# Reordering how feature groups pass through the transpose banks, and moving the one-hot preparation for the next tile into the Gram phase

A Trainium2 kernel in raw Bass, reviewed for correctness before it was run.

## The reference

~~~python
import numpy as np
import jax
import jax.numpy as jnp
def _softmax(x, axis=-1):
    return jax.nn.softmax(x, axis=axis)
def _gelu(x):
    return jax.nn.gelu(x, approximate=True)
def _silu(x):
    return jax.nn.silu(x)
def _sigmoid(x):
    return jax.nn.sigmoid(x)
def _layernorm(x, axis=-1, eps=1e-05):
    m = jnp.mean(x, axis=axis, keepdims=True)
    v = jnp.var(x, axis=axis, keepdims=True)
    return (x - m) / jnp.sqrt(v + eps)
def _scatter_add(tgt, idx, src, axis=0):
    return tgt.at[idx].add(src)
def _segment_sum(src, seg, n):
    return jax.ops.segment_sum(src, seg, n)
kernel_name = 'mk_dlrm_tower_d1_rec_r8_bd556e'
def setup_inputs(seed: int=0):
    np.random.seed(seed)
    _w = jnp.asarray
    def _rec_inputs():
        import jax
        import jax.numpy as jnp
        _tk = jax.random.key(seed)
        ids = jnp.stack([jax.random.randint(jax.random.fold_in(_tk, 200 + f), (512,), 0, v, jnp.int32) for f, v in enumerate([1250, 1000, 1250, 125000, 12500, 12500, 12500, 1250, 1000, 1000, 1000, 1250, 12500, 12500, 12500, 12500, 1250, 12500, 1000, 1000, 1000, 1250, 1000, 1250, 1250, 1000])], axis=1)
        tbl_0 = 0.05 * jax.random.normal(jax.random.fold_in(_tk, 500 + 0), (1250, 128), jnp.float32)
        tbl_1 = 0.05 * jax.random.normal(jax.random.fold_in(_tk, 500 + 1), (1000, 128), jnp.float32)
        tbl_2 = 0.05 * jax.random.normal(jax.random.fold_in(_tk, 500 + 2), (1250, 128), jnp.float32)
        tbl_3 = 0.05 * jax.random.normal(jax.random.fold_in(_tk, 500 + 3), (125000, 128), jnp.float32)
        tbl_4 = 0.05 * jax.random.normal(jax.random.fold_in(_tk, 500 + 4), (12500, 128), jnp.float32)
        tbl_5 = 0.05 * jax.random.normal(jax.random.fold_in(_tk, 500 + 5), (12500, 128), jnp.float32)
        tbl_6 = 0.05 * jax.random.normal(jax.random.fold_in(_tk, 500 + 6), (12500, 128), jnp.float32)
        tbl_7 = 0.05 * jax.random.normal(jax.random.fold_in(_tk, 500 + 7), (1250, 128), jnp.float32)
        tbl_8 = 0.05 * jax.random.normal(jax.random.fold_in(_tk, 500 + 8), (1000, 128), jnp.float32)
        tbl_9 = 0.05 * jax.random.normal(jax.random.fold_in(_tk, 500 + 9), (1000, 128), jnp.float32)
        tbl_10 = 0.05 * jax.random.normal(jax.random.fold_in(_tk, 500 + 10), (1000, 128), jnp.float32)
        tbl_11 = 0.05 * jax.random.normal(jax.random.fold_in(_tk, 500 + 11), (1250, 128), jnp.float32)
        tbl_12 = 0.05 * jax.random.normal(jax.random.fold_in(_tk, 500 + 12), (12500, 128), jnp.float32)
        tbl_13 = 0.05 * jax.random.normal(jax.random.fold_in(_tk, 500 + 13), (12500, 128), jnp.float32)
        tbl_14 = 0.05 * jax.random.normal(jax.random.fold_in(_tk, 500 + 14), (12500, 128), jnp.float32)
        tbl_15 = 0.05 * jax.random.normal(jax.random.fold_in(_tk, 500 + 15), (12500, 128), jnp.float32)
        tbl_16 = 0.05 * jax.random.normal(jax.random.fold_in(_tk, 500 + 16), (1250, 128), jnp.float32)
        tbl_17 = 0.05 * jax.random.normal(jax.random.fold_in(_tk, 500 + 17), (12500, 128), jnp.float32)
        tbl_18 = 0.05 * jax.random.normal(jax.random.fold_in(_tk, 500 + 18), (1000, 128), jnp.float32)
        tbl_19 = 0.05 * jax.random.normal(jax.random.fold_in(_tk, 500 + 19), (1000, 128), jnp.float32)
        tbl_20 = 0.05 * jax.random.normal(jax.random.fold_in(_tk, 500 + 20), (1000, 128), jnp.float32)
        tbl_21 = 0.05 * jax.random.normal(jax.random.fold_in(_tk, 500 + 21), (1250, 128), jnp.float32)
        tbl_22 = 0.05 * jax.random.normal(jax.random.fold_in(_tk, 500 + 22), (1000, 128), jnp.float32)
        tbl_23 = 0.05 * jax.random.normal(jax.random.fold_in(_tk, 500 + 23), (1250, 128), jnp.float32)
        tbl_24 = 0.05 * jax.random.normal(jax.random.fold_in(_tk, 500 + 24), (1250, 128), jnp.float32)
        tbl_25 = 0.05 * jax.random.normal(jax.random.fold_in(_tk, 500 + 25), (1000, 128), jnp.float32)
        _rk = jax.random.fold_in(_tk, 7)
        r_dense_x = -0.000514642 + 1.00011 * jax.random.normal(jax.random.fold_in(_rk, 101), (512, 128), jnp.float32)
        W_top1 = 0.0456912 * jax.random.normal(jax.random.fold_in(_tk, 801), (479, 512), jnp.float32)
        W_top2 = 0.0441942 * jax.random.normal(jax.random.fold_in(_tk, 802), (512, 256), jnp.float32)
        W_top3 = 0.0625 * jax.random.normal(jax.random.fold_in(_tk, 803), (256, 1), jnp.float32)
        b_top1 = jnp.zeros((512,), jnp.float32)
        b_top2 = jnp.zeros((256,), jnp.float32)
        return (r_dense_x, ids, tbl_0, tbl_1, tbl_2, tbl_3, tbl_4, tbl_5, tbl_6, tbl_7, tbl_8, tbl_9, tbl_10, tbl_11, tbl_12, tbl_13, tbl_14, tbl_15, tbl_16, tbl_17, tbl_18, tbl_19, tbl_20, tbl_21, tbl_22, tbl_23, tbl_24, tbl_25, W_top1, b_top1, W_top2, b_top2, W_top3)
    r_dense_x, ids, tbl_0, tbl_1, tbl_2, tbl_3, tbl_4, tbl_5, tbl_6, tbl_7, tbl_8, tbl_9, tbl_10, tbl_11, tbl_12, tbl_13, tbl_14, tbl_15, tbl_16, tbl_17, tbl_18, tbl_19, tbl_20, tbl_21, tbl_22, tbl_23, tbl_24, tbl_25, W_top1, b_top1, W_top2, b_top2, W_top3 = _rec_inputs()
    def _L0_rec_setup():
        import jax, jax.numpy as jnp
        import numpy as np
        F = 26
        D = 128
        B = 2048
        _TRIU_I, _TRIU_J = np.triu_indices(F + 1, k=1)
        _TRIU_I = jnp.asarray(_TRIU_I)
        _TRIU_J = jnp.asarray(_TRIU_J)
        key = jax.random.key(seed)
        k1, k2 = jax.random.split(key)
        sparse_x = jax.random.normal(k1, (B, F, D), dtype=jnp.float32)
        dense_x = jax.random.normal(k2, (B, D), dtype=jnp.float32)
        return {'sparse_x': sparse_x, 'dense_x': dense_x}
    _L0_rec_all = _L0_rec_setup()
    _L0_rec_in = {k: v for k, v in _L0_rec_all.items() if k in ()}
    del _L0_rec_all
    return {'r_dense_x': r_dense_x, 'ids': ids, 'tbl_0': tbl_0, 'tbl_1': tbl_1, 'tbl_2': tbl_2, 'tbl_3': tbl_3, 'tbl_4': tbl_4, 'tbl_5': tbl_5, 'tbl_6': tbl_6, 'tbl_7': tbl_7, 'tbl_8': tbl_8, 'tbl_9': tbl_9, 'tbl_10': tbl_10, 'tbl_11': tbl_11, 'tbl_12': tbl_12, 'tbl_13': tbl_13, 'tbl_14': tbl_14, 'tbl_15': tbl_15, 'tbl_16': tbl_16, 'tbl_17': tbl_17, 'tbl_18': tbl_18, 'tbl_19': tbl_19, 'tbl_20': tbl_20, 'tbl_21': tbl_21, 'tbl_22': tbl_22, 'tbl_23': tbl_23, 'tbl_24': tbl_24, 'tbl_25': tbl_25, 'W_top1': W_top1, 'b_top1': b_top1, 'W_top2': W_top2, 'b_top2': b_top2, 'W_top3': W_top3}
def reference(r_dense_x, ids, tbl_0, tbl_1, tbl_2, tbl_3, tbl_4, tbl_5, tbl_6, tbl_7, tbl_8, tbl_9, tbl_10, tbl_11, tbl_12, tbl_13, tbl_14, tbl_15, tbl_16, tbl_17, tbl_18, tbl_19, tbl_20, tbl_21, tbl_22, tbl_23, tbl_24, tbl_25, W_top1, b_top1, W_top2, b_top2, W_top3):
    import jax
    import jax.numpy as jnp
    def _L0_rec_ref(sparse_x, dense_x):
        import jax, jax.numpy as jnp
        import numpy as np
        F = 26
        D = 128
        B = 2048
        _TRIU_I, _TRIU_J = np.triu_indices(F + 1, k=1)
        _TRIU_I = jnp.asarray(_TRIU_I)
        _TRIU_J = jnp.asarray(_TRIU_J)
        combined = jnp.concatenate([sparse_x, dense_x[:, None, :]], axis=1)
        interact = jnp.einsum('bfd,bgd->bfg', combined, combined)
        return interact[:, _TRIU_I, _TRIU_J]
    e = jnp.stack([tbl_0[ids[:, 0]], tbl_1[ids[:, 1]], tbl_2[ids[:, 2]], tbl_3[ids[:, 3]], tbl_4[ids[:, 4]], tbl_5[ids[:, 5]], tbl_6[ids[:, 6]], tbl_7[ids[:, 7]], tbl_8[ids[:, 8]], tbl_9[ids[:, 9]], tbl_10[ids[:, 10]], tbl_11[ids[:, 11]], tbl_12[ids[:, 12]], tbl_13[ids[:, 13]], tbl_14[ids[:, 14]], tbl_15[ids[:, 15]], tbl_16[ids[:, 16]], tbl_17[ids[:, 17]], tbl_18[ids[:, 18]], tbl_19[ids[:, 19]], tbl_20[ids[:, 20]], tbl_21[ids[:, 21]], tbl_22[ids[:, 22]], tbl_23[ids[:, 23]], tbl_24[ids[:, 24]], tbl_25[ids[:, 25]]], axis=1)
    z = _L0_rec_ref(e, r_dense_x)
    z = z.reshape(z.shape[0], -1)
    h = jnp.concatenate([z, r_dense_x], axis=1)
    h = jnp.maximum(h @ W_top1 + b_top1, 0.0)
    h = jnp.maximum(h @ W_top2 + b_top2, 0.0)
    y = h @ W_top3
    return y
_drawn_inputs = setup_inputs
def setup_inputs(seed=0):
    import zlib
    import numpy as np
    out = dict(_drawn_inputs(seed))
    spreads = {'b_top1': (0.0, 0.1), 'b_top2': (0.0, 0.1)}
    factors = {}
    for name, (base, spread) in spreads.items():
        noise = np.random.default_rng([zlib.crc32(name.encode()), seed]).standard_normal(out[name].shape)
        drawn = base * np.exp(spread * noise) if base else spread * noise
        out[name] = jnp.asarray(drawn.astype(out[name].dtype))
    for name, factor in factors.items():
        out[name] = (out[name] * factor).astype(out[name].dtype)
    return out
~~~

## The kernel before

This version passed the check below.

~~~python
from contextlib import ExitStack
import concourse.bass as bass
from concourse import mybir
F32 = mybir.dt.float32
I32 = mybir.dt.int32
U32 = mybir.dt.uint32
F32R = mybir.dt.float32r
HIGH_BITS = 0xFFFFF000
ALU = mybir.AluOpType
ACT = mybir.ActivationFunctionType
P = 128
BATCH = 512
TILES = BATCH // P
FEATURES = 26
DIM = 128
SLOTS = FEATURES + 1
N1, N2 = 512, 256
C1, C2 = N1 // P, N2 // P
ONEHOT = [1, 8, 9, 10, 18]
ROWS = 1000
RP = 125
RC = ROWS // RP
K = len(ONEHOT)
GATHERED = [f for f in range(FEATURES) if f not in ONEHOT]
SLOT_OF = ONEHOT + GATHERED + [FEATURES]
GROUP = 4
GROUPS = -(-SLOTS // GROUP)
S = 4
R = P // S
FP = 32
QUADS = 4
RQ = R // QUADS
J = 4
NI = -(-SLOTS // J)
RECT = [2 * i * (i - 1) for i in range(NI + 1)]
PLACES = RECT[NI] + (J - 1) * NI
BANK = 512
def pair_places():
    for g in range(SLOTS):
        i, j = divmod(g, J)
        for f in range(g):
            place = RECT[i] + f if f < J * i else RECT[NI] + (J - 1) * i + f - J * i
            yield place, j, f, g
def dlrm_tower(nc, dense, ids, tables, w1_pairs, w1_dense, b1, w2, b2, w3, out):
    with ExitStack() as ctx:
        def sb(name, shape, dt=F32):
            return ctx.enter_context(nc.sbuf_tensor(name, shape, dt))
        def sem(name):
            return ctx.enter_context(nc.semaphore(name))
        ones = sb("ones", [P, P])
        ones_r = sb("ones_r", [P, P], F32R)
        ident = sb("ident", [P, P])
        row_id = sb("row_id", [P, RC])
        raw = [sb(f"raw{k}", [RP, RC * DIM]) for k in range(K)]
        upper = [sb(f"upper{i}", [RP, RC * DIM]) for i in range(2)]
        table_hi = [sb(f"table_hi{k}", [RP, RC * DIM], F32R) for k in range(K)]
        table_lo = [sb(f"table_lo{k}", [RP, RC * DIM], F32R) for k in range(K)]
        w1p_sb = sb("w1p_sb", [PLACES, J, N1])
        w1d_sb = sb("w1d_sb", [DIM, N1])
        w2_sb = sb("w2_sb", [P, C1, N2])
        w3_sb = sb("w3_sb", [P, C2])
        b1_sb = sb("b1_sb", [P, C1])
        b2_sb = sb("b2_sb", [P, C2])
        ids_sb = sb("ids_sb", [P, TILES, FEATURES], I32)
        ids_f = sb("ids_f", [P, TILES, K])
        diag = sb("diag", [P, K, P], F32R)
        onehot = sb("onehot", [RP, K, RC, P], F32R)
        dense_sb = sb("dense_sb", [P, TILES, DIM])
        x = [sb(f"x{b}", [P, FEATURES - K, DIM]) for b in range(2)]
        xt = sb("xt", [P, P, FP])
        dense_t = sb("dense_t", [P, S, R])
        gram = sb("gram", [P, SLOTS, R])
        pairs = sb("pairs", [P, S, PLACES])
        zt = sb("zt", [PLACES, S, J, R])
        h1 = sb("h1", [P, C1, P])
        h2 = sb("h2", [P, C2, P])
        y_row = sb("y_row", [1, BATCH])
        bank_t = [ctx.enter_context(nc.psum_tensor(f"bank_t{i}", [P, BANK], F32)) for i in range(2)]
        bank_g = [ctx.enter_context(nc.psum_tensor(f"bank_g{i}", [P, 2, BANK], F32)) for i in range(2)]
        bank_m = [ctx.enter_context(nc.psum_tensor(f"bank_m{i}", [P, BANK], F32)) for i in range(2)]
        dense_loaded = sem("dense_loaded")
        ids_loaded = sem("ids_loaded")
        table_loaded = [sem(f"table_loaded{k}") for k in range(K)]
        upper_ready = sem("upper_ready")
        hi_ready = sem("hi_ready")
        lo_ready = sem("lo_ready")
        weights_loaded = sem("weights_loaded")
        landed = [{s: sem(f"landed{b}_{s}") for s in range(K, FEATURES)} for b in range(2)]
        ones_ready = sem("ones_ready")
        const_ready = sem("const_ready")
        pads_ready = sem("pads_ready")
        ids_f_ready = sem("ids_f_ready")
        diag_ready = sem("diag_ready")
        id_rows_ready = sem("id_rows_ready")
        onehot_ready = sem("onehot_ready")
        group_ready = sem("group_ready")
        xt_dve, xt_act = sem("xt_dve"), sem("xt_act")
        gram_ready = sem("gram_ready")
        gram_dve, gram_act = sem("gram_dve"), sem("gram_act")
        fold_ready = sem("fold_ready")
        pairs_dve, pairs_act = sem("pairs_dve"), sem("pairs_act")
        zt_ready = sem("zt_ready")
        zt_dve, zt_act = sem("zt_dve"), sem("zt_act")
        h1_ready = sem("h1_ready")
        h1_dve, h1_act = sem("h1_dve"), sem("h1_act")
        h2_ready = sem("h2_ready")
        h2_dve, h2_act = sem("h2_dve"), sem("h2_act")
        y_ready = sem("y_ready")
        y_done = sem("y_done")
        stored = sem("stored")
        ids_tiles = ids.rearrange("(p t) f -> p t f", t=TILES)
        dense_tiles = dense.rearrange("(p t) d -> p t d", t=TILES)
        XT_DVE = GROUPS // 2 + 2
        XT_ACT = GROUPS // 2
        def group_slots(g):
            return range(GROUP * g, min(GROUP * g + GROUP, SLOTS))
        block = ctx.enter_context(nc.Block())
        @block.sync
        def _(sp):
            sp.dma_start(ids_sb[:, :, :], ids_tiles).then_inc(ids_loaded, 16)
            for k, f in enumerate(ONEHOT):
                sp.dma_start(raw[k][:, :], tables[f].rearrange("(p c) d -> p (c d)", c=RC)).then_inc(table_loaded[k], 16)
            sp.wait_ge(y_done, TILES)
            sp.dma_start(out.rearrange("b o -> o b"), y_row[:, :]).then_inc(stored, 16)
            sp.wait_ge(stored, 16)
        @block.gpsimd
        def _(pool):
            pool.wait_ge(ones_ready, 1)
            pool.affine_select(out=ident[:, :], in_=ones[:, :], compare_op=ALU.is_equal, fill=0.0, base=0,
                               pattern=[[-1, P]], channel_multiplier=1).then_inc(const_ready, 1)
            pool.iota(row_id[:, :], [[1, RC]], base=0, channel_multiplier=RC,
                      allow_small_or_imprecise_dtypes=True).then_inc(const_ready, 1)
            pool.wait_ge(ids_loaded, 16)
            for t in range(TILES):
                for g in range(K // GROUP, GROUPS):
                    if t >= 2:
                        pool.wait_ge(group_ready, GROUPS * (t - 2) + g + 1)
                    for s in group_slots(g):
                        if K <= s < FEATURES:
                            f = SLOT_OF[s]
                            pool.indirect_dma_start(
                                x[t % 2][:, s - K, :], None, tables[f][:, :],
                                bass.IndirectOffsetOnAxis(ap=ids_sb[:, t, f:f + 1], axis=0)).then_inc(landed[t % 2][s], 16)
        @block.tensor
        def _(pe):
            def id_rows(t):
                pe.wait_ge(diag_ready, t + 1)
                for b, k0 in enumerate(range(0, K, GROUP)):
                    k1 = min(k0 + GROUP, K)
                    mm = pe.matmul(bank_m[1 - b][:, 0:(k1 - k0) * P], ones_r[:, :], diag[:, k0:k1, :], start=True, stop=True)
                mm.then_inc(id_rows_ready, 1)
            def look_up(t, k):
                if t == 0:
                    pe.wait_ge(hi_ready, k + 1)
                    pe.wait_ge(lo_ready, k + 1)
                pe.wait_ge(onehot_ready, K * t + k + 1)
                for c in range(RC):
                    for part, table in enumerate((table_hi, table_lo)):
                        mm = pe.matmul(bank_t[k // GROUP % 2][:, k % GROUP * P:(k % GROUP + 1) * P],
                                       table[k][:, c * DIM:(c + 1) * DIM], onehot[:, k, c, :],
                                       start=(c == 0 and part == 0), stop=(c == RC - 1 and part == 1))
                if k % GROUP == GROUP - 1:
                    mm.then_inc(group_ready, 1)
            def turn_group(t, g):
                if g >= 3 and g % 2 == 1:
                    pe.wait_ge(xt_act, XT_ACT * t + g // 2)
                if g >= 2 and g % 2 == 0:
                    pe.wait_ge(xt_dve, XT_DVE * t + g // 2)
                for n, s in enumerate(group_slots(g)):
                    if s < K:
                        continue
                    if s < FEATURES:
                        pe.wait_ge(landed[t % 2][s], 16 * (t // 2) + 16)
                        rows = x[t % 2][:, s - K, :]
                    else:
                        pe.wait_ge(dense_loaded, 16)
                        rows = dense_sb[:, t, :]
                    mm = pe.transpose(bank_t[g % 2][:, n * P:(n + 1) * P], rows, ident[:, :])
                mm.then_inc(group_ready, 1)
            def grams(t):
                pe.wait_ge(xt_dve, XT_DVE * t + XT_DVE)
                pe.wait_ge(xt_act, XT_ACT * t + XT_ACT)
                for q in range(QUADS):
                    if q >= 2:
                        pe.wait_ge(gram_dve, QUADS * t + q - 1)
                        pe.wait_ge(gram_act, QUADS * t + q - 1)
                    for n in range(RQ):
                        p0 = S * (q * RQ + n)
                        at = SLOTS * S * (n % GROUP)
                        mm = pe.matmul(bank_g[q % 2][:, n // GROUP, at:at + SLOTS * S], xt[:, p0:p0 + S, :],
                                       xt[:, p0:p0 + S, 0:SLOTS], start=True, stop=True)
                    mm.then_inc(gram_ready, 1)
            def fold(t):
                pe.wait_ge(gram_dve, QUADS * t + QUADS)
                pe.wait_ge(gram_act, QUADS * t + QUADS)
                for i in range(NI):
                    g0, g1 = J * i, min(J * i + J, SLOTS)
                    mm = pe.transpose(bank_g[0][0:(g1 - g0) * R, i // GROUP, (i % GROUP) * P:(i % GROUP + 1) * P],
                                      gram[:, g0:g1, :], ident[:, :])
                    if i % GROUP == GROUP - 1 or i == NI - 1:
                        mm.then_inc(fold_ready, 1)
            def turn_pairs(t):
                pe.wait_ge(pairs_dve, t + 1)
                pe.wait_ge(pairs_act, t + 1)
                for s in range(S):
                    mm = pe.transpose(bank_g[1][0:PLACES, s // 2, (s % 2) * P:(s % 2 + 1) * P],
                                      pairs[:, s, :], ident[:, :])
                    if s % 2 == 1:
                        mm.then_inc(zt_ready, 1)
            def layer_1(t, look_up_next):
                for n in range(C1):
                    pe.matmul(bank_m[n // 2][:, (n % 2) * P:(n % 2 + 1) * P], w1d_sb[:, n * P:(n + 1) * P],
                              dense_t[:, :, :], start=(n % 2 == 0), stop=False, skip_group_check=True)
                look_up_next()
                pe.wait_ge(zt_dve, t + 1)
                pe.wait_ge(zt_act, t + 1)
                for n in range(C1):
                    for j in range(J):
                        mm = pe.matmul(bank_m[n // 2][:, (n % 2) * P:(n % 2 + 1) * P], w1p_sb[:, j, n * P:(n + 1) * P],
                                       zt[:, :, j, :], start=False, stop=(j == J - 1), skip_group_check=True)
                    if n % 2 == 1:
                        mm.then_inc(h1_ready, 1)
            def layer_2(t):
                for n in range(C1):
                    if n == 0:
                        pe.wait_ge(h1_dve, t + 1)
                    if n == 2:
                        pe.wait_ge(h1_act, t + 1)
                    for m in range(C2):
                        mm = pe.matmul(bank_g[0][:, m, 0:P], w2_sb[:, n, m * P:(m + 1) * P], h1[:, n, :],
                                       start=(n == 0), stop=(n == C1 - 1))
                        if n == C1 - 1:
                            mm.then_inc(h2_ready, 1)
            def layer_3(t):
                pe.wait_ge(h2_dve, t + 1)
                pe.wait_ge(h2_act, t + 1)
                for m in range(C2):
                    mm = pe.matmul(bank_m[0][0:1, 0:P], w3_sb[:, m:m + 1], h2[:, m, :], start=(m == 0), stop=(m == C2 - 1))
                mm.then_inc(y_ready, 1)
            pe.wait_ge(const_ready, 3)
            pe.wait_ge(pads_ready, 2)
            id_rows(0)
            for k in range(K):
                look_up(0, k)
            for t in range(TILES):
                fill = iter(range(K) if t + 1 < TILES else ())
                def look_up_next():
                    for k in fill:
                        look_up(t + 1, k)
                        break
                if t + 1 < TILES:
                    id_rows(t + 1)
                for g in range(K // GROUP, GROUPS):
                    turn_group(t, g)
                grams(t)
                look_up_next()
                fold(t)
                look_up_next()
                turn_pairs(t)
                if t + 1 < TILES:
                    pe.wait_ge(onehot_ready, K * (t + 2))
                if t == 0:
                    pe.wait_ge(weights_loaded, 16 * 6)
                layer_1(t, look_up_next)
                look_up_next()
                layer_2(t)
                look_up_next()
                layer_3(t)
                look_up_next()
        def move_group(eng_copy, g):
            slots = group_slots(g)
            n = len(slots)
            return eng_copy(xt[:, :, slots[0]:slots[0] + n],
                            bank_t[g % 2][:, 0:n * P].rearrange("d (s p) -> d p s", p=P))
        def move_gram(eng_copy, q, s):
            rows = slice(FP * s, FP * s + FP)
            src = bank_g[q % 2][rows, :, 0:GROUP * S * SLOTS].rearrange("f b (r s g) -> f b r s g", r=GROUP, s=S)
            dst = gram[rows, :, q * RQ:(q + 1) * RQ].rearrange("f g (b r) -> f b r g", b=2)
            return eng_copy(dst, src[:, :, :, s, :])
        def move_pairs(eng_copy, b):
            i0, i1 = GROUP * b, min(GROUP * b + GROUP, NI)
            for i in range(max(i0, 1), i1):
                np_ = (min(J * i + J, SLOTS) - J * i) * R
                src = bank_g[0][0:np_, b, (i - i0) * P:(i - i0 + 1) * P].rearrange("p (s f) -> p s f", s=S)
                eng_copy(pairs[0:np_, :, RECT[i]:RECT[i + 1]], src[:, :, 0:J * i])
            for j in range(1, J):
                n = (i1 if J * (i1 - 1) + j < SLOTS else i1 - 1) - i0
                rows = slice(R * j, R * j + R)
                src = bank_g[0][rows, b, 0:BANK].rearrange("p (i s f) -> p i s f", i=GROUP, s=S)
                dst = pairs[rows, :, RECT[NI]:].rearrange("p s (i f) -> p i s f", f=J - 1)
                for f in range(j):
                    start = J * i0 + f
                    last = eng_copy(dst[:, i0:i0 + n, :, f],
                                    diagonal(bank_g[0], rows, b, start, n))
            return last
        def diagonal(bank, rows, b, start, n):
            flat = bank[rows, b, :]
            ap = bass.AP(flat.tensor, flat.offset + start, [list(flat.ap[0]), [P + J, n], [FP, S]])
            return ap
        @block.vector
        def _(dve):
            def copy(o, i):
                return dve.tensor_copy(o, i)
            def make_diag(t):
                dve.tensor_tensor(diag[:, :, :], ident[:, None, :].to_broadcast([P, K, P]),
                                  ids_f[:, t, :, None].to_broadcast([P, K, P]),
                                  ALU.mult).then_inc(diag_ready, 1)
            def make_onehot(t, k):
                bank = bank_m[1 - k // GROUP]
                dve.tensor_tensor(onehot[:, k, :, :],
                                  bank[0:RP, None, k % GROUP * P:(k % GROUP + 1) * P].to_broadcast([RP, RC, P]),
                                  row_id[0:RP, :, None].to_broadcast([RP, RC, P]),
                                  ALU.is_equal).then_inc(onehot_ready, 1)
            dve.memset(ones[:, :], 1.0).then_inc(ones_ready, 1)
            dve.wait_ge(ones_ready, 1)
            dve.tensor_copy(ones_r[:, :], ones[:, :]).then_inc(const_ready, 1)
            dve.memset(xt[:, :, SLOTS:], 0.0).then_inc(pads_ready, 1)
            dve.memset(pairs[:, :, :], 0.0).then_inc(pads_ready, 1)
            dve.wait_ge(ids_loaded, 16)
            for k, f in enumerate(ONEHOT):
                dve.tensor_copy(ids_f[:, :, k:k + 1], ids_sb[:, :, f:f + 1]).then_inc(ids_f_ready, 1)
            dve.wait_ge(ids_f_ready, K)
            dve.wait_ge(const_ready, 3)
            make_diag(0)
            dve.wait_ge(id_rows_ready, 1)
            for k in range(K):
                make_onehot(0, k)
            for k in range(K):
                dve.wait_ge(table_loaded[k], 16)
                if k >= 2:
                    dve.wait_ge(hi_ready, k - 1)
                dve.tensor_scalar(upper[k % 2].bitcast(U32)[:, :], raw[k].bitcast(U32)[:, :], HIGH_BITS, None,
                                  ALU.bitwise_and).then_inc(upper_ready, 1)
                dve.wait_ge(upper_ready, k + 1)
                dve.tensor_tensor(table_lo[k][:, :], raw[k][:, :], upper[k % 2][:, :], ALU.subtract).then_inc(lo_ready, 1)
            for t in range(TILES):
                if t + 1 < TILES:
                    dve.wait_ge(id_rows_ready, t + 1)
                    make_diag(t + 1)
                for g in range(0, GROUPS, 2):
                    dve.wait_ge(group_ready, GROUPS * t + g + 1)
                    move_group(copy, g).then_inc(xt_dve, 1)
                    if t + 1 < TILES and g >= (2 if K > GROUP else 0):
                        dve.wait_ge(id_rows_ready, t + 2)
                        n_oh = range(3) if g == 2 else range(3, K) if g == 4 else ()
                        for k in n_oh:
                            make_onehot(t + 1, k)
                n = FEATURES % GROUP
                dve.tensor_copy(dense_t[:, :, :], bank_t[0][:, n * P:(n + 1) * P].rearrange("d (r s) -> d s r", s=S)).then_inc(xt_dve, 1)
                for q in range(QUADS):
                    dve.wait_ge(gram_ready, QUADS * t + q + 1)
                    move_gram(copy, q, 0)
                    move_gram(copy, q, 1).then_inc(gram_dve, 1)
                dve.wait_ge(fold_ready, 2 * t + 1)
                move_pairs(copy, 0).then_inc(pairs_dve, 1)
                dve.wait_ge(zt_ready, 2 * t + 1)
                dve.tensor_copy(zt[:, 0:2, :, :], bank_g[1][0:PLACES, 0, 0:2 * P]).then_inc(zt_dve, 1)
                if t == 0:
                    dve.wait_ge(weights_loaded, 16 * 6)
                dve.wait_ge(h1_ready, 2 * t + 1)
                for n in range(2):
                    last = dve.tensor_scalar(h1[:, n, :], bank_m[0][:, n * P:(n + 1) * P], b1_sb[:, n:n + 1], 0.0,
                                             ALU.add, ALU.max)
                last.then_inc(h1_dve, 1)
                dve.wait_ge(h2_ready, 2 * t + 1)
                dve.tensor_scalar(h2[:, 0, :], bank_g[0][:, 0, 0:P], b2_sb[:, 0:1], 0.0, ALU.add, ALU.max).then_inc(h2_dve, 1)
                dve.wait_ge(y_ready, t + 1)
                dve.tensor_copy(y_row.rearrange("o (r s t) -> o t s r", s=S, t=TILES)[:, t, :, :],
                                bank_m[0][0:1, 0:P].rearrange("o (s r) -> o s r", s=S)).then_inc(y_done, 1)
        @block.scalar
        def _(act):
            def copy(o, i):
                return act.copy(o, i)
            act.dma_start(dense_sb[:, :, :], dense_tiles).then_inc(dense_loaded, 16)
            act.dma_start(w1p_sb[:, :, :], w1_pairs).then_inc(weights_loaded, 16)
            act.dma_start(w1d_sb[:, :], w1_dense).then_inc(weights_loaded, 16)
            act.dma_start(w2_sb[:, :, :], w2.rearrange("(c p) n -> p c n", p=P)).then_inc(weights_loaded, 16)
            act.dma_start(w3_sb[:, :], w3).then_inc(weights_loaded, 16)
            act.dma_start(b1_sb[:, :], b1).then_inc(weights_loaded, 16)
            act.dma_start(b2_sb[:, :], b2).then_inc(weights_loaded, 16)
            for k in range(K):
                act.wait_ge(upper_ready, k + 1)
                act.copy(table_hi[k][:, :], upper[k % 2][:, :]).then_inc(hi_ready, 1)
            act.wait_ge(weights_loaded, 16 * 6)
            act.wait_ge(pads_ready, 2)
            for t in range(TILES):
                for g in range(1, GROUPS, 2):
                    act.wait_ge(group_ready, GROUPS * t + g + 1)
                    move_group(copy, g).then_inc(xt_act, 1)
                for q in range(QUADS):
                    act.wait_ge(gram_ready, QUADS * t + q + 1)
                    move_gram(copy, q, 2)
                    move_gram(copy, q, 3).then_inc(gram_act, 1)
                act.wait_ge(fold_ready, 2 * t + 2)
                move_pairs(copy, 1).then_inc(pairs_act, 1)
                act.wait_ge(zt_ready, 2 * t + 2)
                act.copy(zt[:, 2:4, :, :], bank_g[1][0:PLACES, 1, 0:2 * P]).then_inc(zt_act, 1)
                act.wait_ge(h1_ready, 2 * t + 2)
                for n in range(2, 4):
                    last = act.activation(h1[:, n, :], bank_m[1][:, (n - 2) * P:(n - 1) * P], ACT.Relu, bias=b1_sb[:, n:n + 1])
                last.then_inc(h1_act, 1)
                act.wait_ge(h2_ready, 2 * t + 2)
                act.activation(h2[:, 1, :], bank_g[0][:, 1, 0:P], ACT.Relu, bias=b2_sb[:, 1:2]).then_inc(h2_act, 1)
def kernel(**inputs):
    import numpy as np
    import concourse.bacc as bacc
    from concourse.bass_utils import run_bass_kernel_spmd
    w1 = np.asarray(inputs["W_top1"])
    n_pairs = SLOTS * (SLOTS - 1) // 2
    w1_pairs = np.zeros((PLACES, J, N1), w1.dtype)
    for place, j, f, g in pair_places():
        a, b = sorted((SLOT_OF[f], SLOT_OF[g]))
        w1_pairs[place, j] = w1[a * SLOTS - a * (a + 1) // 2 + b - a - 1]
    data = {
        "dense": np.asarray(inputs["r_dense_x"]),
        "ids": np.asarray(inputs["ids"]),
        "w1_pairs": w1_pairs,
        "w1_dense": w1[n_pairs:],
        "b1": np.asarray(inputs["b_top1"]).reshape(C1, P).T,
        "w2": np.asarray(inputs["W_top2"]),
        "b2": np.asarray(inputs["b_top2"]).reshape(C2, P).T,
        "w3": np.asarray(inputs["W_top3"]).reshape(C2, P).T,
    }
    for f in range(FEATURES):
        data[f"table_{f}"] = np.asarray(inputs[f"tbl_{f}"])
    nc = bacc.Bacc("TRN2", target_bir_lowering=False, num_devices=1)
    arrays, aps = {}, {}
    for name, a in data.items():
        arrays[f"in_{name}"] = np.ascontiguousarray(a)
        aps[name] = nc.dram_tensor(f"in_{name}", a.shape, mybir.dt.from_np(a.dtype), kind="ExternalInput").ap()
    out = nc.dram_tensor("out_y", (BATCH, 1), F32, kind="ExternalOutput").ap()
    dlrm_tower(nc, aps["dense"], aps["ids"], [aps[f"table_{f}"] for f in range(FEATURES)], aps["w1_pairs"],
               aps["w1_dense"], aps["b1"], aps["w2"], aps["b2"], aps["w3"], out)
    r = run_bass_kernel_spmd(nc, [arrays], core_ids=[0])
    return r.results[0]["out_y"]
~~~

## The change

The change gives every (tile, group) pair a running turn number. The parity of the turn picks the PSUM transpose bank and the engine that empties it, so VectorE and ScalarE keep alternating across tile boundaries. Tile 0 processes its gathered groups first, last group leading, so TensorE can transpose them while the one-hot tables are still being split. The id-row and one-hot work for the next tile moves behind the first Gram quad, and ScalarE takes three of the four Gram quadrants while VectorE builds one-hots. The dense slot's second copy gets its own semaphore, `dense_moved`.

~~~diff
--- before.py
+++ after.py
@@ -93,8 +93,9 @@
         diag_ready = sem("diag_ready")
         id_rows_ready = sem("id_rows_ready")
         onehot_ready = sem("onehot_ready")
         group_ready = sem("group_ready")
+        dense_moved = sem("dense_moved")
         xt_dve, xt_act = sem("xt_dve"), sem("xt_act")
         gram_ready = sem("gram_ready")
         gram_dve, gram_act = sem("gram_dve"), sem("gram_act")
         fold_ready = sem("fold_ready")
@@ -109,10 +110,12 @@
         y_done = sem("y_done")
         stored = sem("stored")
         ids_tiles = ids.rearrange("(p t) f -> p t f", t=TILES)
         dense_tiles = dense.rearrange("(p t) d -> p t d", t=TILES)
-        XT_DVE = GROUPS // 2 + 2
-        XT_ACT = GROUPS // 2
+        order = [[*range(K // GROUP, GROUPS)][::-1] + [*range(K // GROUP)] if t == 0 else [*range(GROUPS)]
+                 for t in range(TILES)]
+        turns = [(t, g) for t in range(TILES) for g in order[t]]
+        turn_of = {tg: n for n, tg in enumerate(turns)}
         def group_slots(g):
             return range(GROUP * g, min(GROUP * g + GROUP, SLOTS))
         block = ctx.enter_context(nc.Block())
         @block.sync
@@ -131,11 +134,11 @@
             pool.iota(row_id[:, :], [[1, RC]], base=0, channel_multiplier=RC,
                       allow_small_or_imprecise_dtypes=True).then_inc(const_ready, 1)
             pool.wait_ge(ids_loaded, 16)
             for t in range(TILES):
-                for g in range(K // GROUP, GROUPS):
+                for g in [g for g in order[t] if g >= K // GROUP]:
                     if t >= 2:
-                        pool.wait_ge(group_ready, GROUPS * (t - 2) + g + 1)
+                        pool.wait_ge(group_ready, turn_of[t - 2, g] + 1)
                     for s in group_slots(g):
                         if K <= s < FEATURES:
                             f = SLOT_OF[s]
                             pool.indirect_dma_start(
@@ -148,25 +151,30 @@
                 for b, k0 in enumerate(range(0, K, GROUP)):
                     k1 = min(k0 + GROUP, K)
                     mm = pe.matmul(bank_m[1 - b][:, 0:(k1 - k0) * P], ones_r[:, :], diag[:, k0:k1, :], start=True, stop=True)
                 mm.then_inc(id_rows_ready, 1)
+            def bank_free(turn):
+                if turn >= 2:
+                    pe.wait_ge((xt_dve, xt_act)[turn % 2], turn // 2)
             def look_up(t, k):
                 if t == 0:
                     pe.wait_ge(hi_ready, k + 1)
                     pe.wait_ge(lo_ready, k + 1)
                 pe.wait_ge(onehot_ready, K * t + k + 1)
+                turn = turn_of[t, k // GROUP]
+                if k % GROUP == 0:
+                    bank_free(turn)
                 for c in range(RC):
                     for part, table in enumerate((table_hi, table_lo)):
-                        mm = pe.matmul(bank_t[k // GROUP % 2][:, k % GROUP * P:(k % GROUP + 1) * P],
+                        mm = pe.matmul(bank_t[turn % 2][:, k % GROUP * P:(k % GROUP + 1) * P],
                                        table[k][:, c * DIM:(c + 1) * DIM], onehot[:, k, c, :],
                                        start=(c == 0 and part == 0), stop=(c == RC - 1 and part == 1))
                 if k % GROUP == GROUP - 1:
                     mm.then_inc(group_ready, 1)
             def turn_group(t, g):
-                if g >= 3 and g % 2 == 1:
-                    pe.wait_ge(xt_act, XT_ACT * t + g // 2)
-                if g >= 2 and g % 2 == 0:
-                    pe.wait_ge(xt_dve, XT_DVE * t + g // 2)
+                turn = turn_of[t, g]
+                if g > (K - 1) // GROUP or K % GROUP == 0:
+                    bank_free(turn)
                 for n, s in enumerate(group_slots(g)):
                     if s < K:
                         continue
                     if s < FEATURES:
@@ -174,13 +182,14 @@
                         rows = x[t % 2][:, s - K, :]
                     else:
                         pe.wait_ge(dense_loaded, 16)
                         rows = dense_sb[:, t, :]
-                    mm = pe.transpose(bank_t[g % 2][:, n * P:(n + 1) * P], rows, ident[:, :])
+                    mm = pe.transpose(bank_t[turn % 2][:, n * P:(n + 1) * P], rows, ident[:, :])
                 mm.then_inc(group_ready, 1)
-            def grams(t):
-                pe.wait_ge(xt_dve, XT_DVE * t + XT_DVE)
-                pe.wait_ge(xt_act, XT_ACT * t + XT_ACT)
+            def grams(t, id_rows):
+                pe.wait_ge(xt_dve, (GROUPS * (t + 1) + 1) // 2)
+                pe.wait_ge(xt_act, GROUPS * (t + 1) // 2)
+                pe.wait_ge(dense_moved, t + 1)
                 for q in range(QUADS):
                     if q >= 2:
                         pe.wait_ge(gram_dve, QUADS * t + q - 1)
                         pe.wait_ge(gram_act, QUADS * t + q - 1)
@@ -189,8 +198,10 @@
                         at = SLOTS * S * (n % GROUP)
                         mm = pe.matmul(bank_g[q % 2][:, n // GROUP, at:at + SLOTS * S], xt[:, p0:p0 + S, :],
                                        xt[:, p0:p0 + S, 0:SLOTS], start=True, stop=True)
                     mm.then_inc(gram_ready, 1)
+                    if q == 0 and id_rows:
+                        id_rows(t + 1)
             def fold(t):
                 pe.wait_ge(gram_dve, QUADS * t + QUADS)
                 pe.wait_ge(gram_act, QUADS * t + QUADS)
                 for i in range(NI):
@@ -239,21 +250,22 @@
                 mm.then_inc(y_ready, 1)
             pe.wait_ge(const_ready, 3)
             pe.wait_ge(pads_ready, 2)
             id_rows(0)
-            for k in range(K):
-                look_up(0, k)
             for t in range(TILES):
                 fill = iter(range(K) if t + 1 < TILES else ())
                 def look_up_next():
                     for k in fill:
                         look_up(t + 1, k)
                         break
-                if t + 1 < TILES:
-                    id_rows(t + 1)
-                for g in range(K // GROUP, GROUPS):
-                    turn_group(t, g)
-                grams(t)
+                for g in order[t]:
+                    if t == 0:
+                        for k in range(K):
+                            if k // GROUP == g:
+                                look_up(t, k)
+                    if g >= K // GROUP:
+                        turn_group(t, g)
+                grams(t, id_rows if t + 1 < TILES else None)
                 look_up_next()
                 fold(t)
                 look_up_next()
                 turn_pairs(t)
@@ -266,18 +278,25 @@
                 layer_2(t)
                 look_up_next()
                 layer_3(t)
                 look_up_next()
-        def move_group(eng_copy, g):
+        def move_group(eng, eng_copy, turn):
+            t, g = turns[turn]
             slots = group_slots(g)
             n = len(slots)
-            return eng_copy(xt[:, :, slots[0]:slots[0] + n],
-                            bank_t[g % 2][:, 0:n * P].rearrange("d (s p) -> d p s", p=P))
+            eng.wait_ge(group_ready, turn + 1)
+            eng_copy(xt[:, :, slots[0]:slots[0] + n],
+                     bank_t[turn % 2][:, 0:n * P].rearrange("d (s p) -> d p s", p=P)).then_inc((xt_dve, xt_act)[turn % 2], 1)
+            if FEATURES in slots:
+                eng_copy(dense_t[:, :, :],
+                         bank_t[turn % 2][:, (n - 1) * P:n * P].rearrange("d (r s) -> d s r", s=S)).then_inc(dense_moved, 1)
         def move_gram(eng_copy, q, s):
             rows = slice(FP * s, FP * s + FP)
             src = bank_g[q % 2][rows, :, 0:GROUP * S * SLOTS].rearrange("f b (r s g) -> f b r s g", r=GROUP, s=S)
             dst = gram[rows, :, q * RQ:(q + 1) * RQ].rearrange("f g (b r) -> f b r g", b=2)
             return eng_copy(dst, src[:, :, :, s, :])
+        def dve_quadrants(t):
+            return range(1) if t + 1 < TILES else range(2)
         def move_pairs(eng_copy, b):
             i0, i1 = GROUP * b, min(GROUP * b + GROUP, NI)
             for i in range(max(i0, 1), i1):
                 np_ = (min(J * i + J, SLOTS) - J * i) * R
@@ -333,25 +352,25 @@
                                   ALU.bitwise_and).then_inc(upper_ready, 1)
                 dve.wait_ge(upper_ready, k + 1)
                 dve.tensor_tensor(table_lo[k][:, :], raw[k][:, :], upper[k % 2][:, :], ALU.subtract).then_inc(lo_ready, 1)
             for t in range(TILES):
+                for turn in range(GROUPS * t, GROUPS * (t + 1)):
+                    if turn % 2 == 0:
+                        move_group(dve, copy, turn)
                 if t + 1 < TILES:
-                    dve.wait_ge(id_rows_ready, t + 1)
                     make_diag(t + 1)
-                for g in range(0, GROUPS, 2):
-                    dve.wait_ge(group_ready, GROUPS * t + g + 1)
-                    move_group(copy, g).then_inc(xt_dve, 1)
-                    if t + 1 < TILES and g >= (2 if K > GROUP else 0):
-                        dve.wait_ge(id_rows_ready, t + 2)
-                        n_oh = range(3) if g == 2 else range(3, K) if g == 4 else ()
-                        for k in n_oh:
-                            make_onehot(t + 1, k)
-                n = FEATURES % GROUP
-                dve.tensor_copy(dense_t[:, :, :], bank_t[0][:, n * P:(n + 1) * P].rearrange("d (r s) -> d s r", s=S)).then_inc(xt_dve, 1)
                 for q in range(QUADS):
                     dve.wait_ge(gram_ready, QUADS * t + q + 1)
-                    move_gram(copy, q, 0)
-                    move_gram(copy, q, 1).then_inc(gram_dve, 1)
+                    for s in dve_quadrants(t):
+                        last = move_gram(copy, q, s)
+                    last.then_inc(gram_dve, 1)
+                    if t + 1 < TILES:
+                        if q == 0:
+                            dve.wait_ge(id_rows_ready, t + 2)
+                        make_onehot(t + 1, q)
+                if t + 1 < TILES:
+                    for k in range(QUADS, K):
+                        make_onehot(t + 1, k)
                 dve.wait_ge(fold_ready, 2 * t + 1)
                 move_pairs(copy, 0).then_inc(pairs_dve, 1)
                 dve.wait_ge(zt_ready, 2 * t + 1)
                 dve.tensor_copy(zt[:, 0:2, :, :], bank_g[1][0:PLACES, 0, 0:2 * P]).then_inc(zt_dve, 1)
@@ -383,15 +402,16 @@
                 act.copy(table_hi[k][:, :], upper[k % 2][:, :]).then_inc(hi_ready, 1)
             act.wait_ge(weights_loaded, 16 * 6)
             act.wait_ge(pads_ready, 2)
             for t in range(TILES):
-                for g in range(1, GROUPS, 2):
-                    act.wait_ge(group_ready, GROUPS * t + g + 1)
-                    move_group(copy, g).then_inc(xt_act, 1)
+                for turn in range(GROUPS * t, GROUPS * (t + 1)):
+                    if turn % 2 == 1:
+                        move_group(act, copy, turn)
                 for q in range(QUADS):
                     act.wait_ge(gram_ready, QUADS * t + q + 1)
-                    move_gram(copy, q, 2)
-                    move_gram(copy, q, 3).then_inc(gram_act, 1)
+                    for s in range(len(dve_quadrants(t)), S):
+                        last = move_gram(copy, q, s)
+                    last.then_inc(gram_act, 1)
                 act.wait_ge(fold_ready, 2 * t + 2)
                 move_pairs(copy, 1).then_inc(pairs_act, 1)
                 act.wait_ge(zt_ready, 2 * t + 2)
                 act.copy(zt[:, 2:4, :, :], bank_g[1][0:PLACES, 1, 0:2 * P]).then_inc(zt_act, 1)
~~~

## The check

The check is the build for the chip, then a run in the instruction-level simulator with its race detector on. The run must end, and the outputs must be finite and agree with the reference within bounds. The ways it can end:

A. it passes
B. a data race: two accesses to the same memory (SBUF, PSUM or DRAM) that nothing orders, a PSUM bank conflict among them
C. a semaphore race: a wait that different increments can meet, or an increment or clear that is not ordered with a wait and can change what the wait sees
D. deadlock or hang: instructions wait on each other for ever, whether the build finds the cycle, the simulator stops, or the run times out
E. NaN or inf turns up in an output or on the way
F. wrong values: finite, but they differ from the reference by more than the check allows
G. a read of memory that was never written or still holds another tile's data, or an access out of bounds
H. the build refuses the kernel: no space, an operand or instruction that the hardware rules do not allow, or a check of the builder such as low-precision accumulation
I. the chip stops the program with an error

## The review, before the run

**Turn numbering.** `GROUPS` is 7 and `K // GROUP` is 1, so `order[0]` is 6,5,4,3,2,1,0 and later tiles run 0..6. Turns 0–6 are tile 0, 7–13 tile 1, 14–20 tile 2, 21–27 tile 3. Even turns use `bank_t[0]` and VectorE; odd turns use `bank_t[1]` and ScalarE. `group_ready` rises once per turn in this order, with group 0's increment coming from `look_up(t, 3)`, so `wait_ge(group_ready, turn + 1)` is exact.

**Gram waits.** Cumulative VectorE moves are 4, 7, 11, 14 and ScalarE moves 3, 7, 10, 14. `(GROUPS * (t + 1) + 1) // 2` and `GROUPS * (t + 1) // 2` give these numbers.

**Transpose bank reuse, the least trusted place.** `bank_free(turn)` waits for `turn // 2` increments of the draining engine's `xt_*` semaphore. `move_group` puts that increment on the xt copy. For the group holding the dense slot it then reads the same bank a second time:
`eng_copy(dense_t[:, :, :], bank_t[turn % 2][:, (n - 1) * P:n * P]...).then_inc(dense_moved, 1)`.
Only `grams` waits on `dense_moved`.

- In tiles 1–3, group 6 is the last turn (13, 20, 27). The next write to its bank follows `grams(t)`, so it is safe.
- In tile 0, group 6 is turn 0. VectorE's xt copy raises `xt_dve` to 1, then VectorE reads `bank_t[0]` columns 256:384 into `dense_t`.
- Turn 2 is `turn_group(0, 4)`, whose `bank_free(2)` waits only for `xt_dve >= 1`. It then transposes slots 16–19 into `bank_t[0]` columns 0:512. Slot 18 lands on exactly columns 256:384.
- The `landed` waits concern gathers and order nothing against VectorE. Those gathers are probably finished already, because VectorE splits five tables before its first move, so the overlap is likely real.

TensorE's write and VectorE's dense read are therefore unordered on the same bytes. They also meet in the same bank and quadrants, which the Trainium skill's PSUM page describes as a collision that the hardware does not arbitrate. The old code copied dense last and made `grams` wait for that extra `xt_dve` count. Placing the freeing increment after the dense copy, or having turn 2 also wait on `dense_moved`, would close it.

**`dense_moved` increments.** They come from VectorE, ScalarE, VectorE, ScalarE. Each later one needs a `group_ready` value that TensorE raises after the previous `grams`, so they are ordered.

**`dense_t` and xt overwrites.** The `dense_t` rewrite follows `turn_group(t, 6)`, which is after `layer_1(t - 1)`. Turn 7 rewrites xt only after `look_up(1, 3)`, which follows `grams(0)`. Both are safe.

**diag.** `make_diag(t + 1)` follows the earlier tile's `id_rows_ready` wait, so the dropped wait was redundant.

**onehot.** `make_onehot(t + 1, q)` follows `gram_ready`, which is after every `look_up(t, k)`.

**bank_m.** `id_rows(t + 1)` follows the xt waits of tile t, which VectorE raises after its tile t-1 y copy. ScalarE's reads are covered by `h1_act`. `wait_ge(onehot_ready, K * (t + 2))` still guards `layer_1`.

**Deadlock.** `id_rows` after quad 0 needs `diag_ready`, which VectorE raises before waiting on any gram. The early groups need no table. No cycle found.

**Gathers.** `turn_of[t - 2, g] + 1` matches the reordered release of `x`.

**Gram quadrants.** The two engines read disjoint 32-partition quadrants, and both counters still rise once per quad.

**Build, numerics.** No new tensors, shapes or dtypes; one more semaphore.

Chances: A 4, B 88, C 2, D 1, E 1, F 2, G 1, H 1, I 0.

Forecast: B

## The result

The version failed with a data race.

~~~text
PsumBankConflict: PSUM bank conflict (core 0): PE WRITE(bank_t0) and the earlier DVE READ(bank_t0) both use PSUM bank 0, partitions 0-31, and nothing orders them: the earlier instruction is DVE instruction #27 and engine PE is only synchronized with DVE instructions through #26. Two engines may not access one 2048-byte PSUM bank within the same 32-partition quadrant at the same time, reads included and whether or not their bytes overlap (here partitions 0-127 on DVE and 0-127 on PE): the bank is one single-ported RAM per partition and the hardware does not arbitrate. On trn2 the NEFF runs to completion and NRT reports TRAINIUM_NC_ERROR_TYPE_PSUM_COLLISION (NRT_EXEC_COMPLETED_WITH_ERR, code 1004), a colliding read can return corrupted data and a colliding Activation or DVE write is mostly dropped; measured for every pairing of a PE write, an Activation read or write and a DVE read or write in one block, clean across quadrants and across banks. Order the two with a semaphore wait, or put them on different banks. (neuron-cc's scheduler fences such pairs, in a pass concourse does not run; Tile serializes the accesses to each PSUM bank.)
Prior Instruction I-1310 : DVE TensorCopy out=[dt.float32@dense_t_set:[[128, 128], [1, 128]]] in=[dt.float32@bank_t0_set+256:[[512, 128], [1, 4], [4, 32]]]  update:S[dense_moved]++1
Current Instruction I-354 :  PE Matmult wait:S[landed0_16]>=16 out=[dt.float32@bank_t0_set:[[512, 128], [1, 128]]] in=[dt.float32@ident_set:[[128, 128], [1, 128]], dt.float32@x0_set+1408:[[2688, 128], [1, 128]]] start_tensor_calc=True stop_tensor_calc=True is_transpose=True tile_size=(128, 128) tile_position=(0, 0) 
~~~

## The repair

A later version passed the same check. Against the failing version:

~~~diff
--- before.py
+++ after.py
@@ -284,11 +284,11 @@
             slots = group_slots(g)
             n = len(slots)
             eng.wait_ge(group_ready, turn + 1)
-            eng_copy(xt[:, :, slots[0]:slots[0] + n],
-                     bank_t[turn % 2][:, 0:n * P].rearrange("d (s p) -> d p s", p=P)).then_inc((xt_dve, xt_act)[turn % 2], 1)
             if FEATURES in slots:
                 eng_copy(dense_t[:, :, :],
                          bank_t[turn % 2][:, (n - 1) * P:n * P].rearrange("d (r s) -> d s r", s=S)).then_inc(dense_moved, 1)
+            eng_copy(xt[:, :, slots[0]:slots[0] + n],
+                     bank_t[turn % 2][:, 0:n * P].rearrange("d (s p) -> d p s", p=P)).then_inc((xt_dve, xt_act)[turn % 2], 1)
         def move_gram(eng_copy, q, s):
             rows = slice(FP * s, FP * s + FP)
             src = bank_g[q % 2][rows, :, 0:GROUP * S * SLOTS].rearrange("f b (r s g) -> f b r s g", r=GROUP, s=S)
~~~

## Which parts matter

Each of these was run through the same check:

- only the part of the repair at lines 287 to 288 (from `eng_copy(xt[:, :, slots[0]:slots[0] + n],`) of the failing version: deadlocked ("DeadlockException: Deadlock detected! / simulate(): machine quiescent with 5 timeline(s) still parked — deadlock: /   core 0 I-1312: parked on SemWait { wait: SyncWait { sync_type: semaphore, id: 160, ant_name: Some("group_ready"), wait_mode: sem_ge_imm, wait_value: Some(3), wait_reg: None }, receive_overhead_ns: 11 }")

## Why

The fault is in `move_group`, combined with the new order for tile 0. `move_group` reads one transpose bank twice when the group holds the dense slot. The first read, the `xt` copy, carries the increment of `(xt_dve, xt_act)[turn % 2]`. The second read, into `dense_t`, carries only `dense_moved`.

On TensorE, `bank_free` looks only at the first semaphore: `pe.wait_ge((xt_dve, xt_act)[turn % 2], turn // 2)`. The bank is therefore declared free while one read of it is still to come.

`GROUPS` is 7, and `order[0]` is 6, 5, 4, 3, 2, 1, 0. Group 6, slots 24 to 26, is turn 0 in `bank_t[0]`, and VectorE empties it. The next turn in that bank is turn 2, group 4, slots 16 to 19. `bank_free(2)` asks for `xt_dve >= 1`, which the `xt` copy of turn 0 satisfies.

The message fits this count. Before the loop over tiles, VectorE issues four setup instructions, five id copies, one `make_diag`, five `make_onehot` and ten table-split instructions: 25 in all. The `xt` copy of turn 0 is then #26 and the dense copy #27.

TensorE "is only synchronized with DVE instructions through #26". The prior instruction reads `bank_t0_set+256` and updates `dense_moved`. The current one waits on `landed0_16` and reads `x0_set+1408`, which is (16 - 5) * 128, so it is the transpose of slot 16, the first of group 4. It writes columns 0:128 and the dense copy reads 256:384. The reported conflict is thus over the bank, not over shared bytes. Slot 18, two transposes later, would overwrite the dense columns themselves.

Tiles 1 to 3 do not have the fault. There group 6 is the last turn, and `grams(t)` waits on `dense_moved` before any later write to that bank. The old kernel was safe for a similar reason. Its dense copy came after VectorE's other transpose-bank reads in every tile and raised `xt_dve`, and `grams` waited for that full count.

The repair moves the `xt` copy, with its increment, below the dense copy. VectorE and ScalarE run their queues in order, so the increment that frees the bank now comes from the last read of it. This is a cure: TensorE's write is ordered after both reads. The counts stay the same, because each turn still raises its `xt` semaphore once and each tile raises `dense_moved` once.

The repair's deletion and insertion are one move. With only the deletion at lines 287 to 288, the `xt` copy is gone and nothing raises `xt_dve` or `xt_act`. In code order VectorE finishes turn 0 and then, for turn 2, waits for `group_ready` to reach 3, the parked wait that was printed. TensorE reaches `turn_group(0, 4)` and waits in `bank_free(2)` for `xt_dve >= 1`. It would raise `group_ready` to 3 only after that. VectorE has no remaining `xt_dve` increment to issue, so neither proceeds. That run shows that the increment must be kept; it does not test where it stands.

The insertion without the deletion was not run. Leaving the order as it was and making TensorE also wait on `dense_moved` before turn 2 should close the gap as well; not run. The evidence does not show what values the failing version would have produced, since the checker stopped it first.

## On a chip

It could do harm on a chip: the Trainium skill's PSUM page says a TensorE write meeting a VectorE read in one bank and quadrant is not arbitrated, ends with status 1004, and can give the read wrong data, here `dense_t`, which feeds layer 1. The code leaves room for it, since TensorE may start turn 2 once the `xt` copy completes and the rows of group 4 have landed, with no wait for the dense copy; whether the two overlap on a given run was not run on a chip.

## The review in hindsight

The review chose B and named the cause. The deciding step was to ask which read of the bank carries the freeing increment: "`bank_free(2)` waits only for `xt_dve >= 1`", while the dense copy that follows raises only `dense_moved`, and "Only `grams` waits on `dense_moved`." Writing the turns out as 6 to 0 for tile 0 put group 6 at turn 0 and turn 2 in the same bank. The same listing showed why tiles 1 to 3 were safe.

Its first remedy, the freeing increment after the dense copy, is the repair that passed. It described the overlap through slot 18, on the same bytes. The checker stopped two transposes earlier, at slot 16, whose columns do not overlap the dense read, because sharing the bank is enough. The review also named that bank rule, so this is a difference of place and not a flaw in the argument.

## What to carry to other kernels

When a consumer reads a buffer more than once, the next writer must be ordered after every one of those reads, whether by an increment on the last of them or by a wait on each; list every read of the bank and see which ones the next writer waits for. Check this again when a change reorders work: a read that used to be last before a full wait may now be followed by a rewrite of the same bank. For two engines that nothing orders on PSUM, disjoint columns are no protection, since the bank and quadrant are what collide.
